# Normalised convolutions, a two-dimensional pole-residue spectral layer, and a final convolution

A Trainium2 kernel in Tile, and a series of changes to it. Each change is traced through the code, then its result is given.

The kernel runs in phases over the same samples: two convolutions by strips with group normalisation, forward transforms into `alphad` and `gall`, a pole-residue mixing phase that writes `mixd`, inverse transforms, and a last convolution in BF16. In the mixing phase the loop over `n` makes 64 passes of 32 values of `at`; each pass multiplies one `sk` with one of the two `zs` tiles on TensorE, gathers the result in `ob` and sends it out by DMA during the following pass, or after the loop for the last one. The generators `poles` (VectorE) and `system` (GpSimd masks, TensorE matmuls, mostly ScalarE copies) prepare later `af` and `sk` tiles, and are advanced a step at a time by `next(coming, None)` and `next(steps, None)`. Tile derives the waits from the order in which the code writes and reads each tile, so a generator has to issue its writes before the code issues the reads.

## The inputs

The reference program's inputs, by name, type and shape:

~~~text
x: float32 [16, 16, 256, 256]
L0_conv_weight: float32 [16, 16, 3, 3]
L1_conv_filter_w: float32 [16, 16, 5]
L2_conv_ty: float32 [1, 256]
L2_conv_tx: float32 [1, 256]
L2_conv_weights_pole1: complex64 [16, 16, 4]
L2_conv_weights_pole2: complex64 [16, 16, 4]
L2_conv_weights_residue: complex64 [16, 16, 4, 4]
L3_conv_weight_int8: float32 [16, 16, 3, 3]
L3_conv_scale_weight: float32 [16]
L3_conv_bias: float32 [16]
~~~

## The kernel

This version passes the check below. Parts that the changes do not touch are left out, as marked.

~~~python
from contextlib import ExitStack
import numpy as np
import concourse.bass as bass
import concourse.tile as tile
from concourse import bass_isa, mybir
from concourse._compat import with_exitstack
F32 = mybir.dt.float32
BF16 = mybir.dt.bfloat16
AF = mybir.ActivationFunctionType
ALU = mybir.AluOpType
AX = mybir.AxisListType
PSUM = bass.MemoryType.PSUM
DRAM = bass.MemoryType.DRAM
P = 128
C = 16
S = 8
R = 32
RC = 8
N = 256
NX = 129
NP = 4
KP = C * NP
ROUND = 12582912.0
TWO_PI = float(np.float32(2.0 * np.pi))
BELOW_TWO_PI = 6.283185
# ... lines 26 to 31 left out
    def cos(a, b):
        return np.cos(2.0 * np.pi * (np.outer(a, b) % N) / N)
    def sin(a, b):
        return np.sin(2.0 * np.pi * (np.outer(a, b) % N) / N)
# ... lines 36 to 90 left out
CONST, ROWS, WHERE = constants()
def bc(ap, axis, count):
    ap = ap.unsqueeze(axis)
    shape = list(ap.shape)
    shape[axis] = count
    return ap.to_broadcast(shape)
@with_exitstack
def layers(ctx, tc, x, w0, w1, w3, sw, bias, ty, tx, p1a, p1b, p1c, p2a, p2b, p2c, resa, resb,
           const, rows, out):
    nc = tc.nc
    B = x.shape[0]
    BK = B * C
    BG = 4
    dram = ctx.enter_context(tc.tile_pool(name="dram", bufs=1, space=DRAM))
    x2d = [dram.tile([C, N, N], F32, tag=f"x2d{b}", name=f"x2d{b}") for b in range(B)]
    x3d = [dram.tile([C, N, N], F32, tag=f"x3d{b}", name=f"x3d{b}") for b in range(B)]
    alphad = dram.tile([N, 2, 2, 8, B // BG, NX, BG], F32, tag="alphad", name="alphad")
    mixd = dram.tile([N // 2, 4, C, 2, 2, B, 32], F32, tag="mixd", name="mixd")
    keep = ctx.enter_context(tc.tile_pool(name="keep", bufs=1))
    small = ctx.enter_context(tc.tile_pool(name="small", bufs=4))
    def table(pool, name):
        at, n = WHERE[name]
        t = pool.tile([P, n], F32, tag=f"c_{name}", name=f"c_{name}")
        nc.sync.dma_start(t, const[:, at : at + n])
        return t
    def tt(eng, o, a, b, op):
        eng.tensor_tensor(o, a, b, op)
    V, Q = nc.vector, nc.gpsimd
    MUL, ADD, SUB = ALU.mult, ALU.add, ALU.subtract
    strip = table(keep, "strip").rearrange("p (m s) -> p m s", s=S)
    bc2 = keep.tile([P, B, 8, 2], F32, tag="bc2", name="bc2")
    so = keep.tile([P, 1], F32, tag="so", name="so")
    bi = keep.tile([P, 1], F32, tag="bi", name="bi")
    nc.sync.dma_start(so, sw)
    nc.sync.dma_start(bi, bias)
    def rsqrt(pool, dst, var, shape):
        s = pool.tile(shape, F32, tag="rs_s", name="rs_s")
        r = pool.tile(shape, F32, tag="rs_r", name="rs_r")
        nc.scalar.activation(s, var, AF.Sqrt)
        V.reciprocal(r, s)
        tt(V, r, r, var, MUL)
        tt(V, r, r, s, ADD)
        V.tensor_scalar(r, r, 0.5, None, MUL)
        V.reciprocal(dst, r)
    def strip_weights(pool, src, taps, dtype, name, parts):
        raw = pool.tile([P, taps, C], F32, tag=f"{name}r", name=f"{name}r")
        nc.sync.dma_start(raw, src)
        n = sum(c for _, _, c, _ in parts)
        w = pool.tile([P, n, P], dtype, tag=name, name=name)
        for to, frm, count, m in parts:
            for i in range(count):
                tt(Q, w[:, to + i, :].rearrange("p (o s) -> p o s", s=S), bc(raw[:, frm + i, :], 2, S),
                   bc(strip[:, m, :], 1, C), MUL)
        return w
    def taps3x3(w, flip):
        taps = []
        for dy in (0, -1, 1):
            for dx in (0, -1, 1):
                ky, kx = (1 - dy, 1 - dx) if flip else (1 + dy, 1 + dx)
                far = None if dy == 0 else w[:, (9 if dy < 0 else 12) + kx, :]
                taps.append((dy, dx, w[:, 3 * ky + kx, :], far))
        return taps
    def conv(psum, v, taps, done):
        for t in range(R // 2):
            ps = psum.tile([P, 2, N], F32, tag="ps_c", name="ps_c")
# ... lines 156 to 168 left out
    def by_strip(d):
        return d.rearrange("c (s r) w -> (c s) r w", s=S)
    SL = 32
    CH = 4
    SC = SL // CH
    W1 = 264
    U = N + 3
    def by_slot(d, r, s0, n):
        return d.rearrange("c (y s r) w -> (c y) s r w", y=2, r=4)[:, s0 : s0 + n, r, :]
    quads = [slice(32 * r, 32 * r + 32) for r in range(4)]
    halves = [slice(0, 64), slice(64, 128)]
    with ExitStack() as es:
        wp = es.enter_context(tc.tile_pool(name="a_w", bufs=1))
        xp = es.enter_context(tc.tile_pool(name="a_x", bufs=2 * CH))
        op = es.enter_context(tc.tile_pool(name="a_o", bufs=3))
        sp = es.enter_context(tc.tile_pool(name="a_s", bufs=2))
        cp = es.enter_context(tc.tile_pool(name="a_c", bufs=4))
        ps_0 = es.enter_context(tc.tile_pool(name="a_ps_0", bufs=3, space=PSUM))
        ps_1 = es.enter_context(tc.tile_pool(name="a_ps_1", bufs=2, space=PSUM))
        ps_s = es.enter_context(tc.tile_pool(name="a_ps_s", bufs=1, space=PSUM))
        group, first, ones = table(wp, "group4"), table(wp, "first"), table(wp, "ones")
        wt0 = wp.tile([P, 12, 64], F32, tag="wt0", name="wt0")
        nc.sync.dma_start(wt0, w0)
        wt1 = wp.tile([P, 6 * 64], F32, tag="wt1", name="wt1")
        nc.sync.dma_start(wt1, w1)
        va, vb = (wp.tile([P, SL, N + 2], F32, tag=k, name=k) for k in ("va", "vb"))
        v1 = wp.tile([P, (SL + 1) * W1 + 8], F32, tag="v1", name="v1")
# ... lines 196 to 198 left out
        def cell(n, name):
            return cp.tile([P, n], F32, tag=name, name=name)
        class Chain:
            def __init__(self):
                self.mv = cell(6, "mv")
                self.m3 = self.mv.rearrange("p (k m) -> p k m", m=2)
                Q.memset(self.mv, 0.0)
            def take(self, k, st, pads=None):
                mv = self.m3[:, k, :]
                V.bn_aggr(mv, st.rearrange("p a b -> p (a b)"))
                if pads is not None:
                    f = U / N
                    d, e = cell(1, "pd"), cell(1, "pe")
                    Q.tensor_scalar(d, mv[:, 0:1], pads, None, SUB)
                    tt(Q, e, d, d, MUL)
                    Q.tensor_scalar(mv[:, 0:1], d, f, pads, MUL, ADD)
                    Q.tensor_scalar(e, e, 1.0 - f, mv[:, 1:2], MUL, ADD)
                    Q.tensor_scalar(mv[:, 1:2], e, f, None, MUL)
            def means(self):
                ps = ps_s.tile([P, 16], F32, tag="ps_gn", name="ps_gn")
                nc.tensor.matmul(ps[:, 0:6], lhsT=group, rhs=self.mv, start=True, stop=True)
                gm = self.gm = cell(6, "gm")
                V.tensor_copy(gm, ps[:, 0:6])
                self.g3 = gm.rearrange("p (k m) -> p k m", m=2)
                self.d, self.nm = cell(3, "gd"), cell(3, "nm")
                tt(Q, self.d, self.m3[:, :, 0], self.g3[:, :, 0], SUB)
                tt(Q, self.d, self.d, self.d, MUL)
                Q.tensor_scalar(self.nm, self.g3[:, :, 0], -1.0, None, MUL)
            def spreads(self):
                ps = ps_s.tile([P, 16], F32, tag="ps_gn", name="ps_gn2")
                nc.tensor.matmul(ps[:, 0:3], lhsT=group, rhs=self.d, start=True, stop=True)
                self.var, self.s = cell(3, "gv"), cell(3, "sq")
                V.scalar_tensor_tensor(self.var, ps[:, 0:3], 1e-5, self.g3[:, :, 1], ADD, ADD)
                nc.scalar.activation(self.s, self.var, AF.Sqrt)
            def roots(self):
                r, self.rs, self.bias = cell(3, "rr"), cell(3, "rs"), cell(1, "bi")
                V.reciprocal(r, self.s)
                tt(V, r, r, self.var, MUL)
                tt(V, r, r, self.s, ADD)
                V.tensor_scalar(r, r, 0.5, None, MUL)
                V.reciprocal(self.rs, r)
                tt(V, self.bias, self.nm[:, 0:1], self.rs[:, 0:1], MUL)
            def select(self):
                rn = cell(2, "rn")
                Q.tensor_copy(rn[:, 0:1], self.rs[:, 2:3])
                Q.tensor_scalar(rn[:, 1:2], self.nm[:, 2:3], 2.0, None, MUL)
                self.sel = cp.tile([P, 8, 2], F32, tag="sel", name="sel")
                tt(Q, self.sel, bc(rn, 1, 8), bc(first, 2, 2), MUL)
            def to_all(self, b):
                ps = ps_s.tile([P, 16], F32, tag="ps_gn", name="ps_b")
                nc.tensor.matmul(ps, lhsT=ones, rhs=self.sel.rearrange("p a b -> p (a b)"), start=True, stop=True)
                V.tensor_copy(bc2[:, b, :, :].rearrange("p a b -> p (a b)"), ps)
        class Sample:
            pass
        def new_sample(b):
            o = Sample()
            o.b, o.xt, o.outs = b, [None] * CH, []
            o.st0, o.st1 = (sp.tile([P, SL // 2, 6], F32, tag=k, name=f"{k}_{b}") for k in ("st0", "st1"))
            return o
        def load(o, c):
            o.xt[c] = xp.tile([P, SC, N], F32, tag="xt", name=f"xt{o.b}_{c}")
            for r in range(4):
                nc.sync.dma_start(o.xt[c][quads[r]], by_slot(x[o.b], r, SC * c, SC))
        def see(o, c, part):
            for t in range(2 * part, 2 * part + 2):
                V.bn_stats(o.st0[:, SC // 2 * c + t, :], o.xt[c][:, 2 * t : 2 * t + 2, :].rearrange("p a b -> p (a b)"))
        def windows(o, g, c):
            def act(rows_, slots, src):
                scale, bias = g.rs[rows_, 0:1], g.bias[rows_]
                nc.scalar.activation(va[rows_, slots, 1 : 1 + N], src, AF.Identity, bias=bias, scale=scale)
                for to, frm in ((0, N - 1), (1 + N, 0)):
                    Q.tensor_scalar(va[rows_, slots, to : to + 1], src[:, :, frm : frm + 1], scale, bias, MUL, ADD)
# ... lines 271 to 286 left out
        def layer0(o, t):
            ps = ps_0.tile([P, 2, N], F32, tag="ps_0", name="ps_0")
# ... lines 289 to 301 left out
        def scaled(o, g):
            o.g = g
            o.w1 = sp.tile([P, 6 * 64], F32, tag="w1s", name="w1s")
            Q.tensor_scalar(o.w1, wt1, g.rs[:, 1:2], None, MUL)
            tt(Q, o.w1[:, 0:P], o.w1[:, 0:P], eye, ADD)
        def skewed(o, c, r, on_v=False):
            q_ = quads[r]
            to = v1s[q_, SC * c : SC * c + SC, 7 - r : 7 - r + N]
            if on_v:
                V.tensor_scalar(to, o.xt[c][q_], o.g.nm[q_, 1:2], None, ADD)
            else:
                nc.scalar.activation(to, o.xt[c][q_], AF.Identity, bias=o.g.nm[q_, 1:2])
            if c + 1 == CH and r == 3:
                Q.tensor_copy(v1s[0:64, SL, :], v1s[0:64, 0, :])
        def layer1(o, t):
            ps = ps_1.tile([P, 2, 512], F32, tag="ps_1", name="ps_1")
# ... lines 318 to 327 left out
            if k == 0:
                o.outs.append(op.tile([P, SC, U], F32, tag="x2s", name="x2s"))
# ... lines 330 to 334 left out
        def leave(o, c):
            for r in range(4):
                q_ = quads[r]
                for lo, n in ((0, 3 - r), (U - r, r)):
                    if n:
                        Q.tensor_copy(o.outs[c][q_, :, lo : lo + n], bc(bc(o.g.g3[q_, 1, 0], 1, SC), 2, n))
            for r in range(4):
                Q.dma_start(by_slot(x2d[o.b], r, SC * c, SC), o.outs[c][quads[r], :, 3 - r : 3 - r + N])
            if c == 0:
                o.st2 = sp.tile([P, SL, 6], F32, tag="st2", name=f"st2_{o.b}")
        def leave_stats(o, slots):
            for s_ in slots:
                if s_ < SL:
                    V.bn_stats(o.st2[:, s_, :], o.outs[s_ // SC][:, s_ % SC, :])
        es.enter_context(tc.manual_schedule(engines={
            mybir.EngineType.PE, mybir.EngineType.DVE, mybir.EngineType.Activation, mybir.EngineType.Pool}))
        T = SL // 2
        LAG = 5
# ... lines 353 to 437 left out
    late = ctx.enter_context(tc.tile_pool(name="late", bufs=1))
    gall = late.tile([P, B, P], F32, tag="gall", name="gall")
    def over_step(pool, t, name):
        d = pool.tile([P, 2], F32, tag=f"d_{name}", name=f"d_{name}")
        nc.sync.dma_start(d, t[:, 0:2].to_broadcast([P, 2]))
        r = pool.tile([P, 1], F32, tag=f"r_{name}", name=f"r_{name}")
        tt(V, r, d[:, 1:2], d[:, 0:1], SUB)
        V.tensor_scalar(r, r, float(N), None, MUL)
        V.reciprocal(r, r)
        return r
    FC = 8
    HC = 2
    new = lambda pool, shape, name: pool.tile([P, *shape], F32, tag=name, name=name)
    between = ExitStack()
    late2 = between.enter_context(tc.tile_pool(name="late2", bufs=1))
# ... lines 453 to 457 left out
    def sums_over_q(pool, psum):
# ... lines 459 to 467 left out
        pxr, pxi, px2 = (new(pool, [HC, C], k) for k in ("pxr", "pxi", "px2"))
        cf = new(pool, [HC * C, 4, NP], "cf")
        for k, at in enumerate(blocks):
            nc.sync.dma_start(pyr[at], p1c[0])
# ... lines 472 to 474 left out
        for v in range(2):
            nc.sync.dma_start(cf[64 * v : 64 * v + 64].rearrange("p n m q -> p (n m q)"), resb)
        yield
        for t, k in ((pyi, 0), (pxi, 0)):
            V.tensor_scalar(t, t, turn[:, k : k + 1], None, MUL)
# ... lines 480 to 482 left out
        V.tensor_scalar(pxr, pxr, turn[:, 3:4], None, MUL)
        tt(Q, cf, cf, bc(bc(turn_q, 1, HC * C), 3, NP), MUL)
        yield
        KQ = 4
        for h in range(HC):
            for k0 in range(0, C, KQ):
                e, g = new(pool, [KQ, NX], "qe"), new(pool, [KQ, NX], "qg")
                of = lambda c: bc(c[:, h, k0 : k0 + KQ], 2, NX)
                tt(Q, e, bc(wx, 1, KQ), of(pxi), SUB)
                nc.scalar.activation(g, e, AF.Square)
                tt(Q, g, g, of(px2), ADD)
                yield
                V.reciprocal(g, g)
                yield
                V.scalar_tensor_tensor(e, e, turn[:, 2:3], of(pxr), MUL, ADD)
                tt(V, e, e, g, MUL)
                w = new(pool, [2 * KQ, 2, 8, 8], "qw")
                c0 = h * C + k0
                for v in range(2):
                    tt(Q, w[:, :, v], bc(cf[:, c0 : c0 + KQ].rearrange("p n (m r) q -> p (n m) (r q)", m=2), 3, 8),
                       bc(bc(vi[:, v], 1, 8), 1, 2 * KQ), MUL)
                yield
                for k in range(KQ):
                    ps = psum.tile([P, 512], F32, tag="ps_a", name="ps_t")
                    for m in range(2):
                        nc.tensor.matmul(ps[:, m * NX : (m + 1) * NX], start=m == 0, stop=m == 1, rhs=e[:, k],
                                         lhsT=w[:, 2 * k + m].rearrange("p v r i -> p (v r i)"), skip_group_check=True)
                    nc.scalar.copy(t2[:, h, k0 + k].rearrange("p x r -> p r x"),
                                   ps[:, 0 : 2 * NX].rearrange("p (r x) -> p r x", r=2))
                    if k % 2:
                        yield
        a = new(pool, [HC, C], "qa")
        Q.tensor_copy(a, t2[:, :, :, 0, 0])
        Q.tensor_scalar(t2[:, :, :, 0, 0], t2[:, :, :, 0, 1], -1.0, None, MUL)
        Q.tensor_copy(t2[:, :, :, 0, 1], a)
        yield
    with ExitStack() as es:
        wp = es.enter_context(tc.tile_pool(name="b_w", bufs=1))
        ps_y = es.enter_context(tc.tile_pool(name="b_ps_y", bufs=3, space=PSUM))
        ps_a = es.enter_context(tc.tile_pool(name="b_ps_a", bufs=3, space=PSUM))
        ps_d = es.enter_context(tc.tile_pool(name="b_ps_d", bufs=2, space=PSUM))
# ... lines 524 to 526 left out
        hats = [wp.tile([P, 2, C, 2, KP], F32, tag=f"hat{m}", name=f"hat{m}") for m in range(2)]
        rt = wp.tile([P, C, 2, KP], F32, tag="rt", name="rt")
        xp = es.enter_context(tc.tile_pool(name="b_x", bufs=4))
        up = es.enter_context(tc.tile_pool(name="b_u", bufs=3))
        yp = es.enter_context(tc.tile_pool(name="b_y", bufs=3))
        ap_ = es.enter_context(tc.tile_pool(name="b_a", bufs=3))
        with ExitStack() as tmp:
            tp = tmp.enter_context(tc.tile_pool(name="b_t", bufs=1))
            full = table(tp, "full").rearrange("p (h m f) -> p h m f", m=2, h=2)
            nat, diag = table(tp, "nat"), table(tp, "diag")
            for m, (t, pole) in enumerate(((ty, p1b), (tx, p2b))):
                rs = over_step(tp, t, f"b{m}")
                w = tp.tile([P, 2], F32, tag=f"wn{m}", name=f"wn{m}")
                V.tensor_scalar(w, nat, rs, TWO_PI, MUL, MUL)
                pr, pi, h = (tp.tile([P, C * KP], F32, tag=k, name=f"{k}{m}") for k in ("pr", "pi", "h"))
                nc.sync.dma_start(pr, pole[0:1, :].to_broadcast([P, C * KP]))
                nc.sync.dma_start(pi, pole[1:2, :].to_broadcast([P, C * KP]))
                re, im, nre = (tp.tile([P, 2, C * KP], F32, tag=k, name=f"{k}{m}") for k in
                               ("re", "im", "nre"))
                nw = tp.tile([P, 2], F32, tag=f"nw{m}", name=f"nw{m}")
                V.tensor_scalar(nw, w, -1.0, None, MUL)
                tt(Q, h, pr, pr, MUL)
                for o in range(2):
                    e, g = (tp.tile([P, C * KP], F32, tag=f"{k}{o}", name=f"{k}{m}{o}") for k in ("e", "g"))
# ... lines 551 to 557 left out
                for o in range(2):
                    for i in range(0, C, 8):
                        cols = slice(i * KP, (i + 8) * KP)
                        for r, parts_ in enumerate(((re, im), (im, nre))):
                            ps = ps_y.tile([P, 8, KP], F32, tag="ps_y", name="ps_hat")
                            for k, v_ in enumerate(parts_):
                                nc.tensor.matmul(ps.rearrange("p i k -> p (i k)"), lhsT=full[:, o, k],
                                                 rhs=v_[:, o, cols], start=k == 0, stop=k == 1)
                            nc.scalar.copy(hats[m][:, o, i : i + 8, r, :], ps)
            res = tp.tile([P, 2, C, NP], F32, tag="res", name="res")
            for r in range(2):
                for h in range(2):
                    nc.sync.dma_start(res[h * KP : (h + 1) * KP, r], resa[r])
            for r in range(2):
                tt(V, rt[:, :, r, :].rearrange("p i (k q) -> p i k q", q=NP), bc(res[:, r], 2, C),
                   bc(bc(diag, 1, C), 3, NP), MUL)
        lp = es.enter_context(tc.tile_pool(name="b_l", bufs=2))
        cp = es.enter_context(tc.tile_pool(name="b_c", bufs=2 * BG))
        gp = es.enter_context(tc.tile_pool(name="b_g", bufs=2))
        qp = es.enter_context(tc.tile_pool(name="b_q", bufs=1))
        rows2 = alphad.rearrange("(p s) h r i q x b -> p s h r i q (x b)", s=2)
        es.enter_context(tc.manual_schedule(engines={mybir.EngineType.PE}))
        def quarters(b, g):
            xt = xp.tile([P, 2, 2, N], F32, tag="xt", name="xt")
            nc.sync.dma_start(xt, x2d[b].rearrange("c (h p) w -> p c h w", p=P)[:, 2 * g : 2 * g + 2])
            u = up.tile([P, 2, 2, N], F32, tag="u", name="u")
            V.scalar_tensor_tensor(u[:, 0], xt[:, :, 0, :], bc2[:, b, g, 1:2], xt[:, :, 1, :], ADD, ADD)
            tt(Q, u[:, 1], xt[:, :, 0, :], xt[:, :, 1, :], SUB)
            qd = up.tile([P, 2, 2, 2, P], F32, tag="qd", name="qd")
            for c, op_ in enumerate((ADD, SUB)):
                tt(V, qd[:, c], u[:, :, :, 0:P], u[:, :, :, P:N], op_)
            return qd
        def forth(b, i, v):
            y = yp.tile([P, 2, 3 * P], F32, tag="y", name="y")
            for c in range(2):
                ps = ps_y.tile([P, 512], F32, tag="ps_y", name="ps_y")
                to = ps[:, 0 : 2 * P].rearrange("p (r a f) -> p r a f", r=2, a=2)
                for a in range(2):
                    nc.tensor.matmul(to[:, :, a, :], lhsT=v[:, c, a, i % 2, :], start=a == 0, stop=a == 1,
                                     rhs=y1[:, a].rearrange("p (r f) -> p r f", r=2))
                for a in range(2):
                    nc.tensor.matmul(ps[:, 2 * P : 3 * P], lhsT=v[:, c, a, i % 2, :], start=False, stop=a == 1,
                                     rhs=hats[0][:, a, i].rearrange("p r k -> p (r k)"), skip_group_check=True)
                nc.scalar.activation(y[:, c, :], ps[:, 0 : 3 * P], AF.Copy, scale=bc2[:, b, i // 2, 0:1])
            return y
        def across(b, i, y, al, acc):
            sums = []
            for part, f in ((0, x1), (1, x2)):
                ps = ps_a.tile([P, 512], F32, tag="ps_a", name="ps_a")
                for c, (lo, hi) in enumerate(((0, 65), (65, NX))):
                    nc.tensor.matmul(ps[:, 0 : 2 * NX].rearrange("p (r x) -> p r x", r=2)[:, :, lo:hi],
                                     lhsT=y[:, c, part * P : (part + 1) * P], start=c == 0, stop=c == 1,
                                     rhs=f[:, 2 * lo : 2 * hi].rearrange("p (r x) -> p r x", r=2))
                sums.append(ps[:, 0 : 2 * NX])
            pc = ap_.tile([P, 2 * NX], F32, tag="pc", name="pc")
            nc.scalar.copy(pc, sums[0])
            flat = lambda t: t.rearrange("p r x -> p (r x)")
            V.scalar_tensor_tensor(flat(al[:, 0, :, :, b % BG]), sums[1], not0, pc, MUL, ADD)
# ... lines 616 to 620 left out
            ps = ps_d.tile([P, P], F32, tag="ps_d", name="ps_d")
            for c in range(2):
                nc.tensor.matmul(ps, lhsT=y[:, c, 2 * P :], start=c == 0, stop=c == 1,
                                 rhs=hats[1][:, c, i].rearrange("p r k -> p (r k)"))
            to = acc if i == 0 else gp.tile([P, 2, 2, KP], F32, tag="prod", name="prod")
            tt(V, to, bc(ps.rearrange("p (r k) -> p r k", r=2), 1, 2), bc(rt[:, i], 2, 2), MUL)
            if i:
                tt(Q, acc, acc, to, ADD)
        def project(b, acc):
            pt = gp.tile([P, 2, KP], F32, tag="pt", name="pt")
            qt = gp.tile([P, 2, KP], F32, tag="qt", name="qt")
            tt(V, pt[:, 0, :], acc[:, 0, 0, :], acc[:, 1, 1, :], SUB)
            tt(V, pt[:, 1, :], acc[:, 0, 1, :], acc[:, 1, 0, :], ADD)
            V.tensor_scalar(qt[:, 0, :], pt[:, 1, :], -1.0, None, MUL)
            V.tensor_copy(qt[:, 1, :], pt[:, 0, :])
            ps = ps_d.tile([P, P], F32, tag="ps_d", name="ps_g")
            for w, t in ((m1, pt), (m2, qt)):
                nc.tensor.matmul(ps, lhsT=w, rhs=t.rearrange("p r k -> p (r k)"), start=w is m1, stop=w is m2)
            V.tensor_copy(gall[:, b, :], ps)
        before, accs, due = None, [], []
        aside = sums_over_q(qp, ps_a)
        order = [(b0 + b, i) for b0 in range(0, B, BG) for i in range(0, C, 2) for b in range(BG)]
        for n, (b, i0) in enumerate(order):
            v = quarters(b, i0 // 2)
            if b % BG == 0:
                als = [lp.tile([P, 2, 2, NX, BG], F32, tag=f"al{k}", name=f"al{k}") for k in range(2)]
            if i0 == 0:
                accs.append(cp.tile([P, 2, 2, KP], F32, tag="acc", name="acc"))
            for k in range(2):
                y = forth(b, i0 + k, v)
                if due:
                    project(*due.pop())
                if before:
                    across(*before)
                    if before[1] == C - 1:
                        due.append((before[0], before[-1]))
                before = (b, i0 + k, y, als[k], accs[b])
            if n > 7 and n % 2:
                next(aside, None)
        across(*before)
        project(B - 1, before[-1])
        for _ in aside:
            pass
    with ExitStack() as es:
        ps_s = es.enter_context(tc.tile_pool(name="c_ps_s", bufs=2, space=PSUM))
        ps_m = es.enter_context(tc.tile_pool(name="c_ps_m", bufs=4, space=PSUM))
        zp = es.enter_context(tc.tile_pool(name="c_z", bufs=1))
        fp = es.enter_context(tc.tile_pool(name="c_f", bufs=2))
        lp = es.enter_context(tc.tile_pool(name="c_l", bufs=2))
        sp = es.enter_context(tc.tile_pool(name="c_s", bufs=4))
        gp = es.enter_context(tc.tile_pool(name="c_g", bufs=3))
        op = es.enter_context(tc.tile_pool(name="c_o", bufs=2))
        ep = es.enter_context(tc.tile_pool(name="c_e", bufs=1))
        NF = N // 4
        FB = 4 * B // BG
        def poles(e8):
            af = afs[e8] = new(fp, [HC, 2, C, FC], "af")
            e, g = new(ep, [HC, C, FC], "ae"), new(ep, [HC, C, FC], "ag")
            for h in range(HC):
                tt(V, e[:, h], bc(wy[:, FC * e8 : FC * e8 + FC], 1, C), bc(pyi[:, h], 2, FC), SUB)
            yield
            tt(V, g, e, e, MUL)
            yield
            tt(V, g, g, bc(py2, 3, FC), ADD)
            yield
            V.reciprocal(g, g)
            yield
            for k, at in enumerate(blocks):
                tt(V, af[at, :, 1 - k % 2], e[at], g[at], MUL)
                yield
                tt(V, af[at, :, k % 2], g[at], bc(pyr, 3, FC)[at], MUL)
                yield
        KC = 4
        NE = N // FC
        afs, lss, sks = {}, {}, {}
        def masked(e8, k0):
            if e8 == NE:
                return
            ls = []
            for h in range(HC):
                l = new(lp, [KC, FC, 2, 8], f"l{h}")
                for r in range(2):
                    a = afs[e8][:, h, r, k0 : k0 + KC]
                    tt(Q, l[:, :, :, r], bc(a, 3, 8), bc(bc(mod, 1, FC), 1, KC), MUL)
                ls.append(l.rearrange("p k f r i -> p k (f r i)"))
            lss[e8, k0] = ls
        def system(e8):
            for n in range(2):
                sks[2 * e8 + n] = new(sp, [NX, 2 * C], "sk")
            for k0 in range(0, C, KC):
                masked(*((e8, k0 + KC) if k0 + KC < C else (e8 + 1, 0)))
                ls = lss.pop((e8, k0))
                for k in range(k0, k0 + KC, 2):
                    for h in range(HC):
                        ps = ps_s.tile([P, 2, 512], F32, tag="ps_s", name="ps_s")
                        for d in range(2):
                            nc.tensor.matmul(ps[:, d, 0 : 2 * NX], lhsT=ls[h][:, k + d - k0],
                                             rhs=t2[:, h, k + d].rearrange("p x r -> p (x r)"), start=True, stop=True)
                            if d:
                                for n in range(2):
                                    copy = V.tensor_copy if e8 == 0 and n else nc.scalar.copy
                                    copy(sks[2 * e8 + n][64 * h : 64 * h + 64, :, 2 * k : 2 * k + 4]
                                         .rearrange("p x (k r) -> p x k r", r=2),
                                         ps[64 * n : 64 * n + 64, :, 0 : 2 * NX].rearrange("p k (x r) -> p x k r", r=2))
                            yield
        PX = 32
        GX = 8
        def load(n, h, f, to):
            rows_ = slice(64 * h + 16 * f, 64 * h + 16 * f + 16)
            nc.sync.dma_start(zs[n % 2][rows_, 4 * to : 4 * to + 4].rearrange("p q x b -> p (q x b)"),
                              alphad[4 * n + f, h].rearrange("r i q x b -> (r i) (q x b)"))
        def leave(n, p_):
            nc.sync.dma_start(mixd[2 * n + p_].rearrange("t k r u b g -> (t k r) (u b g)"),
                              obs[n][:, p_].rearrange("p u b g -> p (u b g)"))
        es.enter_context(tc.manual_schedule(engines={
            mybir.EngineType.PE, mybir.EngineType.DVE, mybir.EngineType.Activation, mybir.EngineType.Pool}))
        zs = [new(zp, [FB, NX, BG], f"z{k}") for k in range(2)]
        V.memset(zs[0], 0.0)
        Q.memset(zs[1], 0.0)
        for h in range(HC):
            for f in range(4):
                for to in ((0, 1) if f < 2 else (f,)):
                    load(0, h, f, to)
        for e8 in range(2):
            for _ in poles(e8):
                pass
        masked(0, 0)
        for to in range(2):
            block = zs[0][:, 4 * to : 4 * to + 4]
            V.tensor_scalar(block, block, alone[:, to : to + 1], None, MUL)
        for _ in system(0):
            pass
        def moves(n, at):
            if n and at in (2, 5):
                leave(n - 1, at // 3)
            if n == 1 and at == 0:
                Q.memset(zs[0][:, 0:8], 0.0)
            if n + 1 < NF and at % 3 == 1 and at < 24:
                part = at // 3
                h, f = part % 2, part // 2
                V.memset(zs[(n + 1) % 2][64 * h : 64 * h + 64, 4 * f, 0, 0:1], 0.0)
                load(n + 1, h, f, f)
        obs = {}
        coming = iter(())
        for n in range(NF):
            z, sk = zs[n % 2], sks.pop(n)
            if n % 2 == 0:
                steps = system(n // 2 + 1) if n + 2 < NF else iter(())
                next(steps, None)
            ob = obs[n] = new(op, [2, 2, B, PX], "ob")
            def product(to, x_):
                nc.tensor.matmul(to, lhsT=sk[:, x_], rhs=z[:, :, x_], start=True, stop=True)
            for at in range(PX):
                if at % GX == 0:
                    ps = ps_m.tile([P, GX, 4 * B], F32, tag="ps_m", name="ps_m")
                if at == 0 and n % 2 == 0 and n // 2 + 2 < NE:
                    coming = poles(n // 2 + 2)
                moves(n, at)
                for a in range(4):
                    product(ps[32 * a : 32 * a + 32, at % GX], 1 + PX * a + at)
                if at % GX == GX - 1:
                    v = ps.rearrange("p g (n s b) -> p g n s b", n=2, s=2)
                    other = gp.tile([P, GX, 2, B], F32, tag="other", name="other")
                    nc.scalar.copy(other, v[:, :, :, 1])
                    for u, op_ in enumerate((ADD, SUB)):
                        tt(V, ob[:, :, u, :, at - GX + 1 : at + 1].rearrange("p n b g -> p g n b"), v[:, :, :, 0], other, op_)
                if at == GX:
                    first = slice(0, 32)
                    pe = ps_m.tile([P, GX, 4 * B], F32, tag="ps_m", name="ps_e")
                    product(pe[first, 0], 0)
                    alone_ = gp.tile([P, 2, 2, B], F32, tag="alone_", name="alone_")
                    V.tensor_copy(alone_[first], pe[first, 0].rearrange("p (n s b) -> p n s b", n=2, s=2))
                    for u, (op_, new_, old) in enumerate(((ADD, imag, real), (SUB, real, imag))):
                        e = gp.tile([P, 2, B], F32, tag=f"e{u}", name=f"e{u}")
# ... lines 795 to 799 left out
                if at % 2:
                    next(steps, None)
                if at % 3 == 2:
                    next(coming, None)
            if n % 2:
                for _ in steps:
                    pass
        for p_ in range(2):
            leave(NF - 1, p_)
    between.close()
    last_ = ctx.enter_context(tc.tile_pool(name="last", bufs=1))
    mv3 = last_.tile([P, BK, 2], F32, tag="mv3", name="mv3")
    mx3 = last_.tile([P, BK], F32, tag="mx3", name="mx3")
    mn3 = last_.tile([P, BK], F32, tag="mn3", name="mn3")
    a3 = last_.tile([P, B], F32, tag="a3", name="a3")
    b3 = last_.tile([P, B], F32, tag="b3", name="b3")
    with ExitStack() as es:
        wp = es.enter_context(tc.tile_pool(name="d_w", bufs=1))
        ps_f = es.enter_context(tc.tile_pool(name="d_ps_f", bufs=2, space=PSUM))
        ps_z = es.enter_context(tc.tile_pool(name="d_ps_z", bufs=3, space=PSUM))
        ps_o = es.enter_context(tc.tile_pool(name="d_ps_o", bufs=3, space=PSUM))
# ... lines 821 to 823 left out
        exps = [wp.tile([P, C, 2, P], F32, tag=f"exp{m}", name=f"exp{m}") for m in range(2)]
        op = es.enter_context(tc.tile_pool(name="d_o", bufs=3))
        with ExitStack() as tmp:
            tp = tmp.enter_context(tc.tile_pool(name="d_t", bufs=1))
            quarter, sign = table(tp, "quarter"), table(tp, "sign")
            for m, (t, pole) in enumerate(((ty, p1a), (tx, p2a))):
                tb = tp.tile([P, N], F32, tag="tb", name=f"tb{m}")
                nc.sync.dma_start(tb, t[:, :].to_broadcast([P, N]))
                pr, pi = (tp.tile([P, C], F32, tag=k, name=f"{k}{m}") for k in ("dpr", "dpi"))
# ... lines 833 to 837 left out
                a, u = (tp.tile([P, C, N], F32, tag=k, name=f"{k}{m}") for k in ("da", "du"))
                ex = tp.tile([P, C, N], F32, tag="dex", name=f"dex{m}")
                tt(V, a, bc(tb, 1, C), bc(pr, 2, N), MUL)
                nc.scalar.activation(ex, a, AF.Exp)
                tt(V, u, bc(tb, 1, C), bc(pi, 2, N), MUL)
                V.tensor_scalar(u, u, quarter, None, ADD)
                V.tensor_scalar(a, u, ROUND, ROUND, ADD, SUB)
# ... lines 845 to 851 left out
        fp = es.enter_context(tc.tile_pool(name="d_f", bufs=3))
        tp = es.enter_context(tc.tile_pool(name="d_zt", bufs=5))
        zp = es.enter_context(tc.tile_pool(name="d_z", bufs=3))
        xp = es.enter_context(tc.tile_pool(name="d_x", bufs=4))
        BD = 8
        cells = [(a, c) for a in range(2) for c in range(2)]
        def along_y(b, k, ot):
            ps = ps_z.tile([P, 2, 2, P], F32, tag="ps_z", name="ps_z")
            for a, c in cells:
                for t in range(4):
                    r, half = t // 2, t % 2
                    nc.tensor.matmul(ps[32 * t : 32 * t + 32, a, c, :], lhsT=ot[:, a, k % 2, 2 * c + half, r, b % BD],
                                     rhs=inv[:, a, r], start=True, stop=True)
            zt = tp.tile([P, 2, 2, P], F32, tag="zt", name="zt")
            nc.scalar.copy(zt, ps)
            return zt
        def along_x(b, k, zt, fs, xt):
            ps = ps_o.tile([P, 2, 2, P], F32, tag="ps_o", name="ps_o")
            for a, c in cells:
                nc.tensor.matmul(ps[:, a, c, :], lhsT=zt[:, a, c, :], rhs=last[:, c, :], start=True, stop=False)
                nc.tensor.matmul(ps[:, a, c, :], lhsT=fs[:, k % 2, a, :], rhs=exps[1][:, k, c, :], start=False, stop=True)
            rq = zp.tile([P, 2, 2, P], F32, tag="rq", name="rq")
            nc.scalar.copy(rq, ps)
            w = zp.tile([P, 2, 2, P], F32, tag="w", name="w")
            for h, op_ in enumerate((ADD, SUB)):
                tt(Q, w[:, h], rq[:, 0], rq[:, 1], op_)
            o = zp.tile([P, 2, 2, P], F32, tag="o", name="o")
# ... lines 879 to 884 left out
            st = small.tile([P, 6], F32, tag="st3", name="st3")
# ... lines 886 to 890 left out
        with tc.manual_schedule(engines={mybir.EngineType.PE}):
            before = []
            for k, b in [(k, b) for k in range(0, C, 2) for b in range(B)]:
                if b % BD == 0:
                    ot = op.tile([P, 2, 2, 4, 2, BD, 32], F32, tag="ot", name="ot")
# ... lines 896 to 903 left out
                xt = xp.tile([P, 2, 2, N], F32, tag="xt3", name="xt3")
                nc.sync.dma_start(xt, x2d[b][k : k + 2].rearrange("c (h p) w -> p c h w", p=P))
                fs = fp.tile([P, 2, 2, P], F32, tag="fs", name="fs")
                ps = ps_f.tile([P, 512], F32, tag="ps_f", name="ps_f")
                nc.tensor.matmul(ps, lhsT=gall[:, b, :], start=True, stop=True,
                                 rhs=exps[0][:, k : k + 2].rearrange("p k a y -> p (k a y)"))
                nc.scalar.copy(fs.rearrange("p k a y -> p (k a y)"), ps)
                now = [(b, k_, along_y(b, k_, ot), fs, xt) for k_ in (k, k + 1)]
                for args in before:
# ... lines 913 to 916 left out
        tp = es.enter_context(tc.tile_pool(name="d_e", bufs=1))
        G2 = BK // 2
        new = lambda shape, name: tp.tile(shape, F32, tag=name, name=name)
        ps = ps_f.tile([P, 512], F32, tag="ps_f", name="ps_avg")
        nc.tensor.matmul(ps[:, 0 : 2 * BK], lhsT=mean, rhs=mv3.rearrange("p n m -> p (n m)"),
                         start=True, stop=True)
        avg = new([P, G2, 2, 2], "avg")
        V.tensor_copy(avg.rearrange("p g c m -> p (g c m)"), ps[:, 0 : 2 * BK])
        gm, gv, d = new([P, G2], "gm3"), new([P, G2], "gv3"), new([P, G2, 2], "d3")
        tt(V, gm, avg[:, :, 0, 0], avg[:, :, 1, 0], ADD)
        V.tensor_scalar(gm, gm, 0.5, None, MUL)
        pair = lambda t: t.rearrange("p (g c) -> p g c", c=2)
        tt(V, d, mv3.rearrange("p (g c) m -> p g c m", c=2)[:, :, :, 0], bc(gm, 2, 2), SUB)
        tt(V, d, d, d, MUL)
        ps = ps_f.tile([P, 512], F32, tag="ps_f", name="ps_var")
        nc.tensor.matmul(ps[:, 0:BK], lhsT=mean, rhs=d.rearrange("p g c -> p (g c)"), start=True, stop=True)
        tt(V, d, avg[:, :, :, 1], pair(ps[:, 0:BK]), ADD)
        tt(V, gv, d[:, :, 0], d[:, :, 1], ADD)
        V.tensor_scalar(gv, gv, 0.5, 1e-5, MUL, ADD)
        rstd = new([P, G2], "rstd3")
        rsqrt(tp, rstd, gv, [P, G2])
        far = new([P, G2, 2], "far3")
        tt(V, far, pair(mx3), bc(gm, 2, 2), SUB)
        tt(V, d, bc(gm, 2, 2), pair(mn3), SUB)
        tt(V, far, far, d, ALU.max)
        tt(V, far, far, bc(rstd, 2, 2), MUL)
        top, top_all, inv_scale = new([P, 1], "top"), new([P, 1], "top_all"), new([P, 1], "inv_scale")
        V.tensor_reduce(top, far.rearrange("p g c -> p (g c)"), AX.X, ALU.max)
        Q.partition_all_reduce(top_all, top, P, bass_isa.ReduceOp.max)
        V.tensor_scalar(top_all, top_all, 1.0 / 128.0, None, MUL)
        V.reciprocal(inv_scale, top_all)
        tt(V, so, so, top_all, MUL)
        sc, sh = new([P, B, 8], "sc3"), new([P, B, 8], "sh3")
        by_b = lambda t: t.rearrange("p (b g) -> p b g", b=B)
        V.tensor_scalar(sc, by_b(rstd), inv_scale, None, MUL)
        tt(V, sh, sc, by_b(gm), MUL)
        V.tensor_scalar(sh, sh, -1.0, None, MUL)
        pick = new([P, B, 8, 2], "pick3")
        for src, to in ((sc, a3), (sh, b3)):
            tt(V, pick, bc(src, 3, 2), bc(chan.rearrange("p (g c) -> p g c", c=2), 1, B), MUL)
            V.tensor_reduce(to, pick, AX.XY, ADD)
    with ExitStack() as es:
        wp = es.enter_context(tc.tile_pool(name="e_w", bufs=1))
        xp = es.enter_context(tc.tile_pool(name="e_x", bufs=3))
        up = es.enter_context(tc.tile_pool(name="e_u", bufs=3))
        rp = es.enter_context(tc.tile_pool(name="e_r", bufs=4))
        ps_c = es.enter_context(tc.tile_pool(name="e_ps", bufs=6, space=PSUM))
        wt = strip_weights(wp, w3, 9, BF16, "wt3", [(0, 0, 9, 0), (9, 0, 3, 3), (12, 6, 3, 4)])
        taps = taps3x3(wt, False)
        qs = [wp.tile([P, R, 260], BF16, tag=f"q{k}", name=f"q{k}") for k in range(2)]
# ... lines 967 to 969 left out
        for b in range(B):
            xt = xp.tile([P, R, N], F32, tag="xt4", name=f"xt4_{b}")
            q = qs[b % 2]
            for r in range(0, R, RC):
                rr = slice(r, r + RC)
                nc.sync.dma_start(xt[:, rr, :], by_strip(x3d[b])[:, rr, :])
                u = up.tile([P, RC, N], F32, tag="u", name="u")
# ... lines 977 to 979 left out
            def done(t, ps):
                o = rp.tile([P, 2, N], F32, tag="o", name="o")
                nc.scalar.activation(o, ps, AF.Identity, bias=bi, scale=so)
                xr = xt[:, 2 * t : 2 * t + 2, :]
                tt(V, xr, xr, o, ADD)
                if (2 * t + 2) % RC == 0:
                    rr = slice(2 * t + 2 - RC, 2 * t + 2)
                    Q.dma_start(by_strip(out[b])[:, rr, :], xt[:, rr, :])
            conv(ps_c, q, taps, done)
def laid_out(inputs):
    def parts(a, *axes):
        v = np.ascontiguousarray(a).view(np.float32).reshape(*a.shape, 2)
        return v.transpose(v.ndim - 1, *axes)
    def per_strip(a):
        return np.repeat(np.ascontiguousarray(a).reshape(C, -1), S, axis=0)
    def halves(a):
        a = a.reshape(*a.shape[:2], 2, 8, *a.shape[3:]).swapaxes(2, 3)
        return a.reshape(2, -1, *a.shape[3:])
    def placed(outs, taps):
        w = np.zeros((4, C, 2, len(outs), C, 2), np.float32)
        for row, q, to, tap, pairs in taps:
            for y, z in pairs:
                w[q, :, y, outs.index(to), :, z] = tap
        return w.reshape(P, -1)
    def by_q(a):
        part = lambda o, m: np.stack([a[r if o == m else 1 - r] for r in range(2)], 3)
        a = np.stack([np.stack([part(o, m) for m in range(2)], 3) for o in range(2)])
        return a.reshape(2 * a.shape[1], -1)
# ... lines 1008 to 1046 left out
def kernel(**inputs):
    import concourse.bacc as bacc
    from concourse.bass_utils import run_bass_kernel_spmd
    nc = bacc.Bacc("TRN2", target_bir_lowering=False, num_devices=1)
    given = laid_out({k: np.asarray(v) for k, v in inputs.items()})
    arrays = {f"in_{k}_dram": v for k, v in given.items()}
    args = [nc.dram_tensor(k, v.shape, F32, kind="ExternalInput").ap() for k, v in arrays.items()]
    out = nc.dram_tensor("out_0_dram", given["x"].shape, F32, kind="ExternalOutput").ap()
    with tile.TileContext(nc) as tc:
        layers(tc, *args, out)
    r = run_bass_kernel_spmd(nc, [arrays], core_ids=[0])
    return r.results[0]["out_0_dram"]
~~~

## The check

Each version is built for the chip and then run in the instruction-level simulator with its race detector on. The run must end, and the outputs must be finite and agree with the reference within bounds. A version can fail by a data race (a PSUM bank conflict among them), a semaphore race, a deadlock, NaN or inf, wrong values, a read of memory that it has not written, or a refusal by the build. The simulator fills memory that was never written with NaN and refuses most reads of bytes that still belong to an earlier tile. Tile gives a tile its slot at its first write; tiles of one tag take their slots in the order in which the code first writes them, while other ready work may be reordered; a deadlock over slots is found when the kernel is built.

## Change 1, to the kernel above

~~~diff
--- before.py
+++ after.py
@@ -667,15 +667,14 @@
         zp = es.enter_context(tc.tile_pool(name="c_z", bufs=1))
         fp = es.enter_context(tc.tile_pool(name="c_f", bufs=2))
         lp = es.enter_context(tc.tile_pool(name="c_l", bufs=2))
-        sp = es.enter_context(tc.tile_pool(name="c_s", bufs=4))
+        sp = es.enter_context(tc.tile_pool(name="c_s", bufs=2))
         gp = es.enter_context(tc.tile_pool(name="c_g", bufs=3))
-        op = es.enter_context(tc.tile_pool(name="c_o", bufs=2))
-        ep = es.enter_context(tc.tile_pool(name="c_e", bufs=1))
+        op = es.enter_context(tc.tile_pool(name="c_o", bufs=3))
         NF = N // 4
         FB = 4 * B // BG
         def poles(e8):
             af = afs[e8] = new(fp, [HC, 2, C, FC], "af")
-            e, g = new(ep, [HC, C, FC], "ae"), new(ep, [HC, C, FC], "ag")
+            e, g = new(fp, [HC, C, FC], "ae"), new(fp, [HC, C, FC], "ag")
             for h in range(HC):
                 tt(V, e[:, h], bc(wy[:, FC * e8 : FC * e8 + FC], 1, C), bc(pyi[:, h], 2, FC), SUB)
             yield
@@ -690,39 +689,35 @@
                 yield
                 tt(V, af[at, :, k % 2], g[at], bc(pyr, 3, FC)[at], MUL)
                 yield
-        KC = 4
-        NE = N // FC
+        KC = 8
         afs, lss, sks = {}, {}, {}
-        def masked(e8, k0):
-            if e8 == NE:
+        def masked(n, k0):
+            if n == NF:
                 return
             ls = []
             for h in range(HC):
-                l = new(lp, [KC, FC, 2, 8], f"l{h}")
+                l = new(lp, [KC, 4, 2, 8], f"l{h}")
                 for r in range(2):
-                    a = afs[e8][:, h, r, k0 : k0 + KC]
-                    tt(Q, l[:, :, :, r], bc(a, 3, 8), bc(bc(mod, 1, FC), 1, KC), MUL)
+                    a = afs[n // 2][:, h, r, k0 : k0 + KC, n % 2 * 4 : n % 2 * 4 + 4]
+                    tt(Q, l[:, :, :, r], bc(a, 3, 8), bc(bc(mod, 1, 4), 1, KC), MUL)
                 ls.append(l.rearrange("p k f r i -> p k (f r i)"))
-            lss[e8, k0] = ls
-        def system(e8):
-            for n in range(2):
-                sks[2 * e8 + n] = new(sp, [NX, 2 * C], "sk")
+            lss[n, k0] = ls
+        def system(n):
+            sk = sks[n] = new(sp, [NX, 2 * C], "sk")
             for k0 in range(0, C, KC):
-                masked(*((e8, k0 + KC) if k0 + KC < C else (e8 + 1, 0)))
-                ls = lss.pop((e8, k0))
+                masked(*((n, KC) if k0 == 0 else (n + 1, 0)))
+                ls = lss.pop((n, k0))
                 for k in range(k0, k0 + KC, 2):
-                    for h in range(HC):
-                        ps = ps_s.tile([P, 2, 512], F32, tag="ps_s", name="ps_s")
-                        for d in range(2):
-                            nc.tensor.matmul(ps[:, d, 0 : 2 * NX], lhsT=ls[h][:, k + d - k0],
+                    ps = ps_s.tile([P, 2, 512], F32, tag="ps_s", name="ps_s")
+                    for d in range(2):
+                        for h in range(HC):
+                            nc.tensor.matmul(ps[64 * h : 64 * h + 64, d, 0 : 2 * NX], lhsT=ls[h][:, k + d - k0],
                                              rhs=t2[:, h, k + d].rearrange("p x r -> p (x r)"), start=True, stop=True)
-                            if d:
-                                for n in range(2):
-                                    copy = V.tensor_copy if e8 == 0 and n else nc.scalar.copy
-                                    copy(sks[2 * e8 + n][64 * h : 64 * h + 64, :, 2 * k : 2 * k + 4]
-                                         .rearrange("p x (k r) -> p x k r", r=2),
-                                         ps[64 * n : 64 * n + 64, :, 0 : 2 * NX].rearrange("p k (x r) -> p x k r", r=2))
-                            yield
+                        if d:
+                            copy = V.tensor_copy if n == 0 and k % 4 else nc.scalar.copy
+                            copy(sk[:, :, 2 * k : 2 * k + 4].rearrange("p x (k r) -> p x k r", r=2),
+                                 ps[:, :, 0 : 2 * NX].rearrange("p k (x r) -> p x k r", r=2))
+                        yield
         PX = 32
         GX = 8
         def load(n, h, f, to):
@@ -764,16 +759,14 @@
         coming = iter(())
         for n in range(NF):
             z, sk = zs[n % 2], sks.pop(n)
-            if n % 2 == 0:
-                steps = system(n // 2 + 1) if n + 2 < NF else iter(())
-                next(steps, None)
+            steps = system(n + 1) if n + 1 < NF else iter(())
             ob = obs[n] = new(op, [2, 2, B, PX], "ob")
             def product(to, x_):
                 nc.tensor.matmul(to, lhsT=sk[:, x_], rhs=z[:, :, x_], start=True, stop=True)
             for at in range(PX):
                 if at % GX == 0:
                     ps = ps_m.tile([P, GX, 4 * B], F32, tag="ps_m", name="ps_m")
-                if at == 0 and n % 2 == 0 and n // 2 + 2 < NE:
+                if at == PX // 2 and n % 2 == 0 and n // 2 + 2 < NF // 2:
                     coming = poles(n // 2 + 2)
                 moves(n, at)
                 for a in range(4):
~~~

The change makes `system` build one `sk` per pass `n` with 64-partition matmuls, resizes the `sk`, `ob`, `ae` and `ag` pools, and starts `poles` at `PX // 2`. Two things are to be checked: whether `system(n + 1)` has filled all of its `sk` before pass `n + 1` reads it, for even and odd `n`, and whether `poles` has written every part of `afs[n // 2]` that `masked(n, k0)` reads.

`system(n)` yields once per `d`: two values of `k0`, four of `k`, two of `d`, so 16 yields, the last one after the copy for `k = 14`. Every pass calls `next(steps, None)` at the 16 odd values of `at`, so that copy is issued for even and odd `n` alike, and the drain on odd `n` finds no work. Eight copies of four columns fill all 32. The two `h` matmuls share a bank but write partitions 0–63 and 64–127; the Trainium skill's PSUM page limits a starting matmul's clearing to the quadrants it writes. The next `sk` is complete. Two `sk` slots are enough: the first copy into the `sk` of pass `n + 1` is issued at `at` 3 of pass `n`, after every product of pass `n - 1`, the last readers of that slot.

Entry `e` of `afs` is first read by `masked(2e, 0)`, at the ninth resumption of `system(2e - 1)`: pass 2e−2, `at` 17. `poles(e)` starts in pass 2e−4 at `at` 16 and is resumed 5, 10 and 5 times before `at` 16 of pass 2e−2, 20 in all. It yields four times plus twice per block. The rows of `t2` run v, r, q, i and keep one r for 32 rows, and `k % 2` follows r, so there are four blocks and 12 yields. Every part is written first.

Verdict: it passes the check.

Result: the version passed the check.

## Change 2, on top of change 1

~~~diff
--- before.py
+++ after.py
@@ -792,11 +792,10 @@
                         tt(Q, to, to, e[first], ADD)
                 if at % 2:
                     next(steps, None)
-                if at % 3 == 2:
+                if at % 4 == 2:
                     next(coming, None)
-            if n % 2:
-                for _ in steps:
-                    pass
+            for _ in steps:
+                pass
         for p_ in range(2):
             leave(NF - 1, p_)
     between.close()
~~~

The change advances `coming` when `at % 4 == 2` instead of `at % 3 == 2`, and runs `steps` to its end after every pass rather than after odd ones. Two things are to be checked: whether `poles` has written all of an `afs` entry before `masked` first reads it, and whether each `sk` is complete, with its `lss` entries in step, when the next pass pops it.

`poles(e)` becomes `coming` in pass 2e−4 at `at == PX // 2`. With `at % 4 == 2` it is resumed at 18, 22, 26 and 30 of that pass and eight times in pass 2e−3, which makes 12. It yields four times for `e` and `g` and twice for each of four 32-row blocks (one r of `t2`'s v, r, q, i row order each), and every yield follows its instruction, so the twelfth resumption issues the last `af` write. `masked(2e, 0)`, the first reader, is called at the ninth resumption of `system(2e - 1)`, at `at` 17 of pass 2e−2. The entry is whole by then.

`system(n + 1)` has 16 yields, and the 16 odd values of `at` reach the last one, behind its final copy into `sk`. The added drain therefore only ends the generator. In `lss`, `(n + 1, 0)` was stored by `system(n)`, `(n + 1, 8)` is stored at the first resumption, and `(n + 2, 0)` at the ninth for the next pass. For `n + 2 == NF`, `masked` returns and nothing pops that key. Each pass pops a complete `sk`.

Verdict: it passes the check.

Result: the version passed the check.

## Change 3, to the kernel above

~~~diff
--- before.py
+++ after.py
@@ -799,7 +799,7 @@
                         tt(Q, to, to, e[first], ADD)
                 if at % 2:
                     next(steps, None)
-                if at % 3 == 2:
+                if at % 4 == 2:
                     next(coming, None)
             if n % 2:
                 for _ in steps:
~~~

The change advances the `coming` generator at every fourth value of `at` instead of every third, leaving `system` and its steps as they are. Two things are to be checked: whether `poles(e8 + 1)` has written every block of its `af` by the step at which `system(e8)` calls `masked(e8 + 1, 0)`, and whether each `poles` generator has issued all its writes before `coming` is replaced.

`system(m)` yields once per `d`: four values of `k0`, two of `k`, two of `h`, two of `d`, 32 yields. It calls `masked(m + 1, 0)` on entering `k0 = 12`, after 24 yields, so at the 25th resumption. One resumption comes at the top of the even pass 2m−2, 16 in that pass, and the eighth of pass 2m−1 is at `at` 15. `poles(m + 1)` becomes `coming` at `at` 0 of pass 2m−2. It is resumed at 2, 6, … 30 there, eight times, and at 2, 6, 10 and 14 of pass 2m−1: 12 before `at` 15.

Its yields are four plus two per block. The rows of `t2` run v, r, q, i and keep one r for 32 rows; `k % 2` follows that r, so there are four blocks and 12 yields, each behind its instruction. The twelfth resumption issues the last block's write, one value of `at` before the read.

`coming` is replaced at `at` 0 of the next even pass, after 16 resumptions. By then all 12 steps have been issued, and the generator has ended.

Verdict: it passes the check.

Result: the version passed the check.
